# A change to a kernel

A Trainium2 kernel in raw Bass. Each change is traced through the code before it is run; then its result is given, and at the end why.

## The inputs

The reference program's inputs, by name, type and shape:

~~~text
r_dense_features: float32 [512, 128]
ids: int32 [512, 26]
tbl_0: float32 [1250, 128]
tbl_1: float32 [1000, 128]
tbl_2: float32 [1250, 128]
tbl_3: float32 [1250, 128]
tbl_4: float32 [12500, 128]
tbl_5: float32 [1250, 128]
tbl_6: float32 [125000, 128]
tbl_7: float32 [1000, 128]
tbl_8: float32 [12500, 128]
tbl_9: float32 [1250, 128]
tbl_10: float32 [1250, 128]
tbl_11: float32 [1250, 128]
tbl_12: float32 [12500, 128]
tbl_13: float32 [1000, 128]
tbl_14: float32 [12500, 128]
tbl_15: float32 [12500, 128]
tbl_16: float32 [1000, 128]
tbl_17: float32 [12500, 128]
tbl_18: float32 [1250, 128]
tbl_19: float32 [1000, 128]
tbl_20: float32 [1250, 128]
tbl_21: float32 [1000, 128]
tbl_22: float32 [12500, 128]
tbl_23: float32 [1000, 128]
tbl_24: float32 [1250, 128]
tbl_25: float32 [1000, 128]
W_top1: float32 [607, 512]
b_top1: float32 [512]
W_top2: float32 [512, 256]
b_top2: float32 [256]
W_top3: float32 [256, 1]
~~~

## The kernel

This version passes the check below.

~~~python
from contextlib import ExitStack
import numpy as np
import concourse.bass as bass
from concourse import mybir
F32 = mybir.dt.float32
F32R = mybir.dt.float32r
I32 = mybir.dt.int32
ALU = mybir.AluOpType
ACT = mybir.ActivationFunctionType
TABLES = 26
FEATURES = TABLES + 1
SLOTS = 32
COLUMNS = 14
PAIR_PARTS = 4
HOT = (0, 2, 1, 7, 13, 16, 19, 21, 23, 25)
HOT_PARTS = (10, 10, 8, 8, 8, 8, 8, 8, 8, 8)
STEPS = ((0, 8, 2), (0, 0, 8), (1, 8, 2), (1, 0, 8)) + tuple((n, 0, 8) for n in range(2, len(HOT)))
STEP_PARTS = 8
GATHERED = tuple(i for i in range(TABLES) if i not in HOT)
UNIT, BLOCK = 32, 64
TOGETHER = 4
GROUPS = len(GATHERED) // TOGETHER
UNITS_PER_TILE = 4
GATHERS = UNITS_PER_TILE * GROUPS
TURN_EARLY = {4 + u: u for u in range(8)}
EARLY = len(TURN_EARLY)
WARM = (4, 4, 4, 2)
FEATURE_OF = (0, *(1 + i for i in HOT), *(1 + i for i in GATHERED))
def pair_places():
    for k in range(4):
        for g in range(SLOTS):
            for i in range(PAIR_PARTS):
                c = 4 * i + k
                if g >= FEATURES or c >= COLUMNS:
                    yield 32 * k + g, i, None, False
                elif c + 1 <= g <= c + 13:
                    yield 32 * k + g, i, (c, g), False
                elif c + COLUMNS < FEATURES and g != c + COLUMNS:
                    yield 32 * k + g, i, (min(g, c + COLUMNS), max(g, c + COLUMNS)), True
                else:
                    yield 32 * k + g, i, None, False
FREE_ROWS = ((27, 5, 0, 4), (59, 5, 0, 4), (91, 5, 0, 3), (123, 3, 0, 3), (64, 64, 3, 1))
def dense_places():
    return [(p, i) for row, rows, part, parts in FREE_ROWS for p in range(row, row + rows) for i in range(part, part + parts)]
def pieces():
    whole = [(n * BLOCK, BLOCK) for n in range(7)]
    return whole + [(7 * BLOCK, UNIT), (7 * BLOCK + UNIT, UNIT)]
PIECES = pieces()
def pieces_through(sample):
    return sum(first + count <= sample for first, count in PIECES)
def dlrm_program(nc, ids, gathered_tables, hot_ids, hot_tables, dense_t, w_pairs, w_again, w2, columns, last_rows, late_rows, y):
    dim, batch = dense_t.shape
    P = 128
    tiles, units, blocks = batch // P, batch // UNIT, batch // BLOCK
    tile_blocks, quads = P // BLOCK, BLOCK // 4
    hidden1, hidden2 = w_pairs.shape[2], w2.shape[1]
    n1, n2 = hidden1 // P, hidden2 // P
    n_hot = len(HOT)
    table_ring, ids_ring, unit_ring = 5, 4, 8
    n_steps = len(STEPS)
    hot_list = [(n, c) for n, (of, first, count) in enumerate(STEPS) for c in range(count)]
    act_share = [i for i, (n, c) in enumerate(hot_list) if c == 5]
    assert GROUPS == 4 and len(GATHERED) % TOGETHER == 0 and hidden1 == 512 and 1 + n_hot + len(GATHERED) == FEATURES
    with ExitStack() as ctx:
        def sbuf(name, shape, dt=F32):
            return ctx.enter_context(nc.sbuf_tensor(name, shape, dt))
        def psum(name, shape):
            return ctx.enter_context(nc.psum_tensor(name, shape, F32))
        def sem(name):
            return ctx.enter_context(nc.semaphore(name))
        ids_sb = sbuf("ids_sb", [P, tiles + 1, GATHERS], I32)
        row_at = sbuf("row_at", [P, tiles, GATHERS], I32)
        rows = sbuf("rows", [P, unit_ring, GROUPS, dim])
        dense_sb = sbuf("dense_sb", [P, batch])
        features_t = sbuf("features_t", [P, batch, SLOTS])
        pairs = sbuf("pairs", [P, 2, 2, PAIR_PARTS, P])
        late_sb = sbuf("late_sb", [P, PAIR_PARTS], I32)
        w_pairs_sb = sbuf("w_pairs_sb", [P, PAIR_PARTS, hidden1])
        w_again_sb = sbuf("w_again_sb", [P, PAIR_PARTS, hidden1])
        w2_sb = sbuf("w2_sb", [P, n1, hidden2])
        b1_sb = sbuf("b1_sb", [P, n1])
        last_rows_sb = sbuf("last_rows_sb", [P, 2, hidden2])
        hidden1_t = sbuf("hidden1_t", [P, n1, P])
        biased2 = sbuf("biased2", [P, hidden2])
        weighed2 = sbuf("weighed2", [P, 2, hidden2])
        ones = sbuf("ones", [1, P])
        y_columns = sbuf("y_columns", [P, tiles])
        y_rows = sbuf("y_rows", [tiles, P])
        ident = sbuf("ident", [P, P])
        row_ids = sbuf("row_ids", [P, 2, max(HOT_PARTS)])
        hot_ids_sb = sbuf("hot_ids_sb", [P, ids_ring, batch], I32)
        table_sb = sbuf("table_sb", [P, table_ring, STEP_PARTS * dim])
        table_hi = sbuf("table_hi", [P, 3, STEP_PARTS * dim], F32R)
        table_lo = sbuf("table_lo", [P, 3, STEP_PARTS * dim], F32R)
        distance = sbuf("distance", [P, 2, batch])
        one_hot = sbuf("one_hot", [P, 2, STEP_PARTS, batch], F32R)
        turn_ps = psum("turn_ps", [P, 2, 512])
        gram_ps = psum("gram_ps", [P, 2, quads, 2 * SLOTS])
        layer1_ps = psum("layer1_ps", [P, 512])
        layer2_ps = psum("layer2_ps", [P, 512])
        ids_in, dense_in, rows_found = sem("ids_in"), sem("dense_in"), sem("rows_found")
        hot_ids_in = [sem(f"hot_ids_in{n}") for n in range(n_hot)]
        hot_in = [sem(f"hot_in{n}") for n in range(n_steps)]
        weights_in, pair_weights_in = sem("weights_in"), sem("pair_weights_in")
        w_summed, start_zeroed = sem("w_summed"), sem("start_zeroed")
        ones_made = sem("ones_made")
        ident_zeroed, ident_made, row_ids_made = sem("ident_zeroed"), sem("ident_made"), sem("row_ids_made")
        hi_made, hi_banked, lo_made, distance_made = sem("hi_made"), sem("hi_banked"), sem("lo_made"), sem("distance_made")
        one_hot_dve, one_hot_act = sem("one_hot_dve"), sem("one_hot_act")
        step_used, hot_placed = sem("step_used"), sem("hot_placed")
        dense_joined = [sem(f"dense_joined{t}") for t in range(tiles)]
        rows_in = [sem(f"rows_in{u}") for u in range(units)]
        first_ids_in = sem("first_ids_in")
        last_rows_in = sem("last_rows_in")
        turned, placed = sem("turned"), sem("placed")
        dense_placed = sem("dense_placed")
        gram_done, pairs_act, pairs_dve, folded = sem("gram_done"), sem("pairs_act"), sem("pairs_dve"), sem("folded")
        layer1_done, layer1_out = sem("layer1_done"), sem("layer1_out")
        layer2_done, layer2_biased = sem("layer2_done"), sem("layer2_biased")
        y_out, y_turned, y_copied, y_stored = sem("y_out"), sem("y_turned"), sem("y_copied"), sem("y_stored")
        n_pair_loads, n_other_loads = 2, 4
        first_gathered = 1 + n_hot
        flat_features = features_t[:, :, :].rearrange("p b s -> p (b s)")
        def turned_at(u):
            return turn_ps[:, u % 2, :]
        def unit_columns(u):
            return features_t[:, u * UNIT:(u + 1) * UNIT, first_gathered:FEATURES]
        def turned_unit(u):
            return turned_at(u).rearrange("p (b s) -> p b s", s=TOGETHER * GROUPS)
        last_turned = turned_at(units)[:, 0:UNIT * TOGETHER].rearrange("p (b s) -> p b s", s=TOGETHER)
        def pair_block(n, j, k):
            count = len(range(k, COLUMNS, 4))
            first, size = PIECES[n]
            b, nq = first % P + j, size // 4
            at = 2 * COLUMNS * (j % 2)
            src = gram_ps[32 * j:32 * j + FEATURES, n % 2, 0:nq, at:at + 2 * COLUMNS].rearrange("p q (h c) -> p q h c", h=2)
            src = src[:, :, :, k:k + 4 * (count - 1) + 1:4].rearrange("p q h i -> p h i q")
            return pairs[32 * k:32 * k + FEATURES, first // P % 2, :, 0:count, b:b + 4 * (nq - 1) + 1:4], src
        def quadrants_of_act(n):
            return (0,) if n == 7 else (0, 1)
        def hot_bank(n):
            return gram_ps[:, (n + n_hot) % 2, 0:quads // 2, :].rearrange("p q c -> p (q c)")
        banks = [layer1_ps[:, :], layer2_ps[:, :], gram_ps[:, 0, quads // 2:, :].rearrange("p q c -> p (q c)")]
        banked = [(n, c, min(count - c, 4)) for n, (of, first, count) in enumerate(STEPS) for c in range(0, count, 4)]
        def banked_before(n):
            return len([at for at in banked if at[0] < n])
        def columns_of(c, count):
            return slice(c * dim, (c + count) * dim)
        def row_id(n, c):
            of, first, count = STEPS[n]
            return row_ids[:, int(HOT_PARTS[of] != STEP_PARTS), first + c:first + c + 1]
        def last_of_table(n):
            return n + 1 == n_steps or STEPS[n + 1][0] != STEPS[n][0]
        def steps_through(table):
            return len([at for at in STEPS if at[0] <= table])
        def one_hot_at(i):
            n, c = hot_list[i]
            return one_hot[:, n % 2, c, :]
        def parts_made(n, of_act):
            return len([i for i, (m, c) in enumerate(hot_list) if m < n and (i in act_share) == of_act])
        layer1_at = [layer1_ps[:, m * P:(m + 1) * P] for m in range(n1)]
        layer2_at = [layer2_ps[:, h * hidden2:(h + 1) * hidden2] for h in range(2)]
        spare = gram_ps[:, 1, quads // 2:quads // 2 + 2, :].rearrange("p q c -> p (q c)")
        last_layer1_at = [layer1_ps[:, 0:P], turn_ps[:, 0, 0:P], turn_ps[:, 1, 0:P], spare]
        y_rows_at = layer1_ps[0:tiles, P:2 * P]
        def table_of(n):
            of, first, count = STEPS[n]
            at = (sum(HOT_PARTS[:of]) + first) * dim
            return hot_tables[:, at:at + count * dim]
        with nc.Block() as block:
            @block.sync
            def _(sp):
                sp.dma_start(ids_sb[:, 0:2, :], ids[:, 0:2, :]).then_inc(first_ids_in, 16)
                for n, (of, first, count) in enumerate(STEPS):
                    if n == 2:
                        sp.wait_ge(hot_in[0], 16)
                    if of != STEPS[n - 1][0] or n == 0:
                        if of >= ids_ring:
                            sp.wait_ge(one_hot_dve, parts_made(steps_through(of - ids_ring), False))
                            sp.wait_ge(one_hot_act, parts_made(steps_through(of - ids_ring), True))
                        sp.dma_start(hot_ids_sb[:, of % ids_ring, :], hot_ids[of:of + 1, :].broadcast_to([P, batch])).then_inc(hot_ids_in[of], 16)
                    if n >= table_ring:
                        sp.wait_ge(lo_made, banked_before(n - table_ring + 1))
                    if n >= 2:
                        sp.dma_start(table_sb[:, n % table_ring, 0:count * dim], table_of(n)).then_inc(hot_in[n], 16)
                    if n == 3:
                        sp.dma_start(ids_sb[:, 2:, :], ids[:, 2:, :]).then_inc(ids_in, 16)
                sp.dma_start(dense_sb[:, :], dense_t).then_inc(dense_in, 16)
                sp.dma_start(w_pairs_sb[:, :, :], w_pairs).then_inc(pair_weights_in, 16)
                sp.dma_start(w_again_sb[:, :, :], w_again).then_inc(pair_weights_in, 16)
                sp.dma_start(w2_sb[:, :, :], w2.rearrange("(c p) n -> p c n", p=P)).then_inc(weights_in, 16)
                sp.dma_start(last_rows_sb[:, :, :], last_rows.broadcast_to([P, 2, hidden2])).then_inc(weights_in, 16)
                sp.dma_start(b1_sb[:, :], columns).then_inc(weights_in, 16)
                sp.dma_start(late_sb[:, :], late_rows).then_inc(weights_in, 16)
                def join_dense(t):
                    at = 0
                    for row, rows, part, parts in FREE_ROWS:
                        sp.dma_start(pairs[row:row + rows, t % 2, 0, part:part + parts, :],
                                     dense_t[at:at + rows * parts, t * P:(t + 1) * P].rearrange("(r i) b -> r i b", i=parts)
                                     ).then_inc(dense_joined[t], 16)
                        at += rows * parts
                sp.wait_ge(start_zeroed, 4)
                join_dense(0)
                join_dense(1)
                for t in range(tiles - 2):
                    sp.wait_ge(layer1_done, (t + 1) * n1)
                    join_dense(t + 2)
                sp.wait_ge(y_copied, 1)
                sp.dma_start(y.rearrange("(t p) o -> t (p o)", p=P), y_rows[:, :]).then_inc(y_stored, 16)
                sp.wait_ge(y_stored, 16)
            @block.gpsimd
            def _(pool):
                nc.gpsimd.memset(ident[:, :], 0.0).then_inc(ident_zeroed, 1)
                for kind, parts in enumerate((STEP_PARTS, max(HOT_PARTS))):
                    nc.gpsimd.iota(row_ids[:, kind, 0:parts], pattern=[[1, parts]], base=0, channel_multiplier=parts,
                                   allow_small_or_imprecise_dtypes=True).then_inc(row_ids_made, 1)
                pool.wait_ge(ident_zeroed, 1)
                nc.gpsimd.affine_select(out=ident[:, :], in_=ident[:, :], compare_op=ALU.not_equal, fill=1.0,
                                        base=0, pattern=[[-1, P]], channel_multiplier=1).then_inc(ident_made, 1)
                for t in range(tiles):
                    pool.wait_ge(rows_found, 1 + min(t, 1))
                    for h in range(UNITS_PER_TILE):
                        u = UNITS_PER_TILE * t + h
                        if unit_ring <= u < unit_ring + EARLY:
                            pool.wait_ge(step_used, [n for n, early in TURN_EARLY.items() if early == u - unit_ring][0] + 1)
                        elif u >= unit_ring + EARLY:
                            pool.wait_ge(turned, u - unit_ring - EARLY + 1)
                        for m in range(GROUPS):
                            at = h * GROUPS + m
                            pool.indirect_dma_start(rows[:, u % unit_ring, m, :], None, gathered_tables,
                                                    bass.IndirectOffsetOnAxis(ap=row_at[:, t, at:at + 1], axis=0)
                                                    ).then_inc(last_rows_in if t == tiles - 1 and at == GATHERS - 1
                                                               else rows_in[UNITS_PER_TILE * t + h], 16)
            @block.scalar
            def _(act):
                act.dma_start(table_sb[:, 0, 0:STEPS[0][2] * dim], table_of(0)).then_inc(hot_in[0], 16)
                act.dma_start(table_sb[:, 1, :], table_of(1)).then_inc(hot_in[1], 16)
                def place_unit(u):
                    if u >= EARLY:
                        act.wait_ge(turned, u - EARLY + 1)
                    else:
                        act.wait_ge(step_used, [n for n, early in TURN_EARLY.items() if early == u][0] + 1)
                    act.copy(unit_columns(u), turned_unit(u)).then_inc(placed, 1)
                def place_last_unit():
                    u, most = units - 1, TOGETHER * (GROUPS - 1)
                    act.wait_ge(turned, u - EARLY + 1)
                    act.copy(unit_columns(u)[:, :, 0:most], turned_unit(u)[:, :, 0:most]).then_inc(placed, 1)
                    act.wait_ge(turned, u - EARLY + 2)
                    act.copy(unit_columns(u)[:, :, most:], last_turned).then_inc(placed, 1)
                def act_part(n):
                    at = [hot_list[i][0] for i in act_share].index(n)
                    return at, act_share[at]
                def distance_part(n):
                    of = STEPS[n][0]
                    at, i = act_part(n)
                    act.wait_ge(hot_ids_in[of], 16)
                    if at >= 2:
                        act.wait_ge(one_hot_act, at - 1)
                    nc.scalar.activation(distance[:, at % 2, :], hot_ids_sb[:, of % ids_ring, :], ACT.Abs, scale=-1.0,
                                         bias=row_id(*hot_list[i])).then_inc(distance_made, 1)
                def one_hot_part(n):
                    at, i = act_part(n)
                    if n >= 2:
                        act.wait_ge(step_used, n - 1)
                    act.wait_ge(distance_made, at + 1)
                    nc.scalar.activation(one_hot_at(i), distance[:, at % 2, :], ACT.Relu, scale=-1.0,
                                         bias=1.0).then_inc(one_hot_act, 1)
                def high_part(n):
                    act.wait_ge(hot_in[n], 16)
                    if n >= 3:
                        act.wait_ge(step_used, n - 2)
                    own = columns_of(0, STEPS[n][2])
                    nc.scalar.activation(table_hi[:, n % 3, own], table_sb[:, n % table_ring, own], ACT.Copy).then_inc(hi_made, 1)
                def bank_high(n):
                    for at, (step, c, count) in enumerate(banked):
                        if step == n:
                            if at >= 3:
                                act.wait_ge(lo_made, at - 2)
                            act.wait_ge(hi_made, n + 1)
                            nc.scalar.activation(banks[at % 3][:, 0:count * dim], table_hi[:, n % 3, columns_of(c, count)].bitcast(F32),
                                                 ACT.Copy).then_inc(hi_banked, 1)
                def copy_whole(n):
                    of = STEPS[n][0]
                    act.wait_ge(step_used, n + 1)
                    for first, end in ((0, BLOCK), (BLOCK, batch)) if of == n_hot - 1 else ((0, batch),):
                        act.copy(features_t[:, first:end, 1 + of], hot_bank(of)[:, first:end]).then_inc(hot_placed, 1)
                high_part(0)
                bank_high(0)
                high_part(1)
                bank_high(1)
                act.wait_ge(row_ids_made, 2)
                distance_part(1)
                one_hot_part(1)
                high_part(2)
                bank_high(2)
                high_part(3)
                bank_high(3)
                for n in range(2, n_steps):
                    if STEPS[n][2] == STEP_PARTS:
                        one_hot_part(n)
                    if last_of_table(n - 1):
                        copy_whole(n - 1)
                    if n + 2 < n_steps:
                        high_part(n + 2)
                    if n + 1 < n_steps and STEPS[n + 1][2] == STEP_PARTS:
                        distance_part(n + 1)
                    if n + 2 < n_steps:
                        bank_high(n + 2)
                    if n - 1 in TURN_EARLY:
                        place_unit(TURN_EARLY[n - 1])
                copy_whole(n_steps - 1)
                place_unit(TURN_EARLY[n_steps - 1])
                def pairs_of_act(n, quadrants=(0, 1)):
                    act.wait_ge(gram_done, n + 1)
                    for j in quadrants:
                        for k in range(4):
                            last = act.copy(*pair_block(n, j, k))
                    if j == quadrants_of_act(n)[-1]:
                        last.then_inc(pairs_act, 1)
                def layer1_relu(t, at):
                    if t >= 1:
                        act.wait_ge(layer2_done, t)
                    for m in range(n1):
                        if t < tiles - 1:
                            act.wait_ge(layer1_done, (t + 1) * n1)
                        else:
                            act.wait_ge(layer1_done, t * n1 + m + 1)
                        nc.scalar.activation(hidden1_t[:, m, :], at[m], ACT.Relu, bias=b1_sb[:, m:m + 1]).then_inc(layer1_out, 1)
                act.wait_ge(weights_in, 16 * n_other_loads)
                pairs_of_act(0)
                pairs_of_act(1)
                place_unit(8)
                pairs_of_act(2)
                place_unit(9)
                layer1_relu(0, layer1_at)
                pairs_of_act(3)
                place_unit(10)
                pairs_of_act(4)
                place_unit(11)
                layer1_relu(1, layer1_at)
                pairs_of_act(5, (0,))
                place_unit(12)
                place_unit(13)
                pairs_of_act(5, (1,))
                pairs_of_act(6, (0,))
                place_unit(14)
                pairs_of_act(6, (1,))
                pairs_of_act(7, (0,))
                place_last_unit()
                layer1_relu(2, layer1_at)
                pairs_of_act(8)
                layer1_relu(tiles - 1, last_layer1_at)
                act.wait_ge(y_turned, 1)
                act.copy(y_rows[:, :], y_rows_at).then_inc(y_copied, 1)
            @block.vector
            def _(dve):
                nc.vector.memset(features_t[:, 0:batch // 2, FEATURES:SLOTS], 0.0).then_inc(start_zeroed, 1)
                dve.wait_ge(first_ids_in, 16)
                nc.vector.tensor_tensor(row_at[:, 0, :], ids_sb[:, 1, :], ids_sb[:, 0, :], ALU.add).then_inc(rows_found, 1)
                nc.vector.memset(features_t[:, batch // 2:, FEATURES:SLOTS], 0.0).then_inc(start_zeroed, 1)
                dve.wait_ge(row_ids_made, 2)
                def find_other_rows():
                    dve.wait_ge(ids_in, 16)
                    starts = ids_sb[:, 0:1, :].broadcast_to([P, tiles - 1, GATHERS])
                    nc.vector.tensor_tensor(row_at[:, 1:, :], ids_sb[:, 2:, :], starts, ALU.add).then_inc(rows_found, 1)
                def low_pieces(n, pieces):
                    for at in [at for at, (step, c, count) in enumerate(banked) if step == n][pieces]:
                        step, c, count = banked[at]
                        own = columns_of(c, count)
                        dve.wait_ge(hi_banked, at + 1)
                        nc.vector.tensor_tensor(table_lo[:, n % 3, own], table_sb[:, n % table_ring, own],
                                                banks[at % 3][:, 0:count * dim], ALU.subtract).then_inc(lo_made, 1)
                first_piece, second_piece = slice(0, 1), slice(1, None)
                for i, (n, c) in enumerate(hot_list):
                    of = STEPS[n][0]
                    if c == 0:
                        dve.wait_ge(hot_ids_in[of], 16)
                        if n >= 2:
                            dve.wait_ge(step_used, n - 1)
                    if i not in act_share:
                        nc.vector.tensor_scalar(one_hot_at(i), hot_ids_sb[:, of % ids_ring, :], row_id(n, c),
                                                None, ALU.is_equal).then_inc(one_hot_dve, 1)
                    if n == 0 and c == 1:
                        low_pieces(0, first_piece)
                    if n == 1 and c == 2:
                        low_pieces(1, first_piece)
                    if n == 1 and c == 4:
                        low_pieces(1, second_piece)
                    if n == 3 and c == 0:
                        find_other_rows()
                    if n == n_steps - 1 and c in (1, 4):
                        nc.vector.memset(pairs[:, c // 4, :, :, :], 0.0).then_inc(start_zeroed, 1)
                    if n + 1 < n_steps and n > 0:
                        if c == (7 if n == 1 else min(2, STEPS[n][2] - 1)):
                            low_pieces(n + 1, first_piece)
                        if c == (7 if n == 1 else min(6, STEPS[n][2] - 1)):
                            low_pieces(n + 1, second_piece)
                dve.wait_ge(dense_in, 16)
                nc.vector.tensor_copy(features_t[:, :, 0], dense_sb[:, :]).then_inc(dense_placed, 1)
                dve.wait_ge(pair_weights_in, 16 * n_pair_loads)
                for n in range(PAIR_PARTS):
                    nc.vector.tensor_tensor(w_pairs_sb[:, n, :], w_pairs_sb[:, n, :], w_again_sb[:, n, :], ALU.add).then_inc(w_summed, 1)
                def pairs_of_dve(n):
                    dve.wait_ge(gram_done, n + 1)
                    for j in [j for j in range(4) if j not in quadrants_of_act(n)]:
                        for k in range(4):
                            last = nc.vector.tensor_copy(*pair_block(n, j, k))
                    last.then_inc(pairs_dve, 1)
                def fold(n):
                    dve.wait_ge(pairs_act, n + 1)
                    dve.wait_ge(pairs_dve, n + 1)
                    first, size = PIECES[n]
                    dve.wait_ge(dense_joined[first // P], 16 * len(FREE_ROWS))
                    b = first % P
                    both = pairs[:, first // P % 2, :, :, b:b + size]
                    late = late_sb[:, :].rearrange("p (i o) -> p i o", o=1).broadcast_to([P, PAIR_PARTS, size])
                    nc.vector.copy_predicated(both[:, 0], late, both[:, 1]).then_inc(folded, 1)
                def score(t):
                    dve.wait_ge(layer2_done, t + 1)
                    biased = layer2_at[t % 2]
                    if t < tiles - 1:
                        nc.vector.tensor_tensor(biased2[:, :], layer2_at[t % 2], last_rows_sb[:, 0, :], ALU.add).then_inc(layer2_biased, 1)
                        dve.wait_ge(layer2_biased, t + 1)
                        biased = biased2[:, :]
                    nc.vector.scalar_tensor_tensor(weighed2[:, t % 2, :], biased, 0.0, last_rows_sb[:, 1, :], ALU.max, ALU.mult,
                                                   accum_out=y_columns[:, t:t + 1]).then_inc(y_out, 1)
                nc.vector.memset(ones[:, :], 1.0).then_inc(ones_made, 1)
                dve.wait_ge(weights_in, 16 * n_other_loads)
                pairs_of_dve(0)
                pairs_of_dve(1)
                fold(0)
                fold(1)
                pairs_of_dve(2)
                fold(2)
                pairs_of_dve(3)
                fold(3)
                score(0)
                pairs_of_dve(4)
                fold(4)
                pairs_of_dve(5)
                fold(5)
                score(1)
                pairs_of_dve(6)
                pairs_of_dve(7)
                fold(6)
                fold(7)
                pairs_of_dve(8)
                fold(8)
                score(2)
                score(3)
            @block.tensor
            def _(pe):
                def turn_unit(u):
                    if u >= 2:
                        pe.wait_ge(placed, u - 1)
                    pe.wait_ge(rows_in[u], 16 * GROUPS)
                    for m in range(GROUPS):
                        out = turned_unit(u)[:, :, m * TOGETHER:(m + 1) * TOGETHER].rearrange("p b s -> p s b")
                        last = nc.tensor.transpose(out, rows[:, u % unit_ring, m, :], ident[:, :])
                    if u >= EARLY:
                        last.then_inc(turned, 1)
                def turn_last_unit():
                    u = units - 1
                    pe.wait_ge(placed, u - 1)
                    pe.wait_ge(rows_in[u], 16 * (GROUPS - 1))
                    for m in range(GROUPS - 1):
                        out = turned_unit(u)[:, :, m * TOGETHER:(m + 1) * TOGETHER].rearrange("p b s -> p s b")
                        last = nc.tensor.transpose(out, rows[:, u % unit_ring, m, :], ident[:, :])
                    last.then_inc(turned, 1)
                    pe.wait_ge(placed, u)
                    pe.wait_ge(last_rows_in, 16)
                    nc.tensor.transpose(last_turned.rearrange("p b s -> p s b"), rows[:, u % unit_ring, GROUPS - 1, :], ident[:, :]).then_inc(turned, 1)
                def products(n):
                    first, size = PIECES[n]
                    if n < 2:
                        pe.wait_ge(dense_placed, 1)
                        pe.wait_ge(hot_placed, n_hot + n)
                    pe.wait_ge(placed, (first + size) // UNIT + (first + size == batch))
                    if n >= 2:
                        pe.wait_ge(pairs_act, n - 1)
                        pe.wait_ge(pairs_dve, n - 1)
                    for q in range(size // 4):
                        for h in range(2):
                            b = first + q * 4 + 2 * h
                            last = nc.tensor.matmul(gram_ps[64 * h:64 * h + SLOTS + FEATURES, n % 2, q, 0:4 * COLUMNS],
                                                    flat_features[:, b * SLOTS:b * SLOTS + SLOTS + FEATURES],
                                                    features_t[:, b:b + 2, 0:2 * COLUMNS], start=True, stop=True)
                    last.then_inc(gram_done, 1)
                def layer1_pairs(t, m, at):
                    pe.wait_ge(folded, pieces_through((t + 1) * P))
                    for i in range(PAIR_PARTS):
                        last = nc.tensor.matmul(at[m], w_pairs_sb[:, i, m * P:(m + 1) * P], pairs[:, t % 2, 0, i, :],
                                                start=(i == 0), stop=(i == PAIR_PARTS - 1))
                    last.then_inc(layer1_done, 1)
                def layer1(t, parts):
                    if t >= 1:
                        pe.wait_ge(layer1_out, t * n1)
                    for m in parts:
                        layer1_pairs(t, m, layer1_at)
                def layer2(t):
                    if t >= 1:
                        pe.wait_ge(layer2_biased, t)
                    for i in range(n1):
                        if t == tiles - 1:
                            pe.wait_ge(layer1_out, t * n1 + i + 1)
                        elif i == 0:
                            pe.wait_ge(layer1_out, (t + 1) * n1)
                        last = nc.tensor.matmul(layer2_at[t % 2], hidden1_t[:, i, :], w2_sb[:, i, :],
                                                start=(i == 0 and t < tiles - 1), stop=(i == n1 - 1))
                    last.then_inc(layer2_done, 1)
                def last_bias():
                    pe.wait_ge(layer2_biased, tiles - 1)
                    pe.wait_ge(weights_in, 16 * n_other_loads)
                    pe.wait_ge(ones_made, 1)
                    nc.tensor.matmul(layer2_at[(tiles - 1) % 2], ones[:, :], last_rows_sb[0:1, 0, :], start=True, stop=False)
                pe.wait_ge(ident_made, 1)
                for copies in WARM:
                    idents = ident[:, :].rearrange("p (o c) -> p o c", o=1).broadcast_to([P, copies, P])
                    nc.tensor.matmul(turn_ps[:, 1, 0:copies * P], ident[:, :], idents, start=True, stop=True)
                for i, (n, c) in enumerate(hot_list):
                    of, first, count = STEPS[n]
                    if c == STEP_PARTS - 2 and n in TURN_EARLY:
                        turn_unit(TURN_EARLY[n])
                    if c == 0 and of >= 2:
                        pe.wait_ge(hot_placed, of - 1)
                    if c == 0:
                        pe.wait_ge(hi_made, n + 1)
                    if c % 4 == 0:
                        pe.wait_ge(lo_made, banked.index((n, c, min(count - c, 4))) + 1)
                    if i in act_share:
                        pe.wait_ge(one_hot_act, act_share.index(i) + 1)
                    else:
                        pe.wait_ge(one_hot_dve, i + 1 - len([a for a in act_share if a < i]))
                    own = columns_of(c, 1)
                    begins, ends = n == 0 or of != STEPS[n - 1][0], last_of_table(n)
                    nc.tensor.matmul(hot_bank(of), table_hi[:, n % 3, own], one_hot_at(i),
                                     start=(begins and c == 0), stop=False)
                    last = nc.tensor.matmul(hot_bank(of), table_lo[:, n % 3, own], one_hot_at(i),
                                            start=False, stop=(ends and c == count - 1))
                    if c == count - 1:
                        last.then_inc(step_used, 1)
                products(0)
                products(1)
                turn_unit(8)
                products(2)
                turn_unit(9)
                pe.wait_ge(w_summed, PAIR_PARTS)
                layer1(0, (0, 1, 2, 3))
                products(3)
                turn_unit(10)
                layer2(0)
                products(4)
                layer1(1, (0, 1))
                turn_unit(11)
                layer1(1, (2, 3))
                products(5)
                turn_unit(12)
                layer2(1)
                turn_unit(13)
                products(6)
                turn_unit(14)
                layer1(2, (0,))
                products(7)
                layer1(2, (1, 2))
                turn_last_unit()
                layer1(2, (3,))
                products(8)
                layer2(2)
                for m in range(n1):
                    layer1_pairs(tiles - 1, m, last_layer1_at)
                last_bias()
                layer2(tiles - 1)
                pe.wait_ge(y_out, tiles)
                nc.tensor.transpose(y_rows_at, y_columns[:, :], ident[:, :]).then_inc(y_turned, 1)
def kernel(**inputs):
    import numpy as _np
    import concourse.bacc as _bacc
    from concourse import mybir as _mybir
    from concourse.bass_utils import run_bass_kernel_spmd as _run
    nc = _bacc.Bacc("TRN2", target_bir_lowering=False, num_devices=1)
    arrays = {}
    def give(name, a):
        a = _np.ascontiguousarray(a)
        arrays[f"in_{name}"] = a
        return nc.dram_tensor(f"in_{name}", a.shape, _mybir.dt.from_np(a.dtype), kind="ExternalInput").ap()
    w1 = _np.asarray(inputs["W_top1"])
    dim = inputs["r_dense_features"].shape[1]
    pair_row = {}
    for a in range(FEATURES):
        for b in range(a + 1, FEATURES):
            pair_row[a, b] = dim + len(pair_row)
    w_pairs = _np.zeros((128, PAIR_PARTS, w1.shape[1]), w1.dtype)
    late_rows = _np.zeros((128, PAIR_PARTS), _np.int32)
    for p, i, pair, late in pair_places():
        late_rows[p, i] = late
        if pair is not None:
            w_pairs[p, i] = w1[pair_row[tuple(sorted(FEATURE_OF[s] for s in pair))]]
    w_again = _np.zeros_like(w_pairs)
    for d, (p, i) in enumerate(dense_places()):
        w_pairs[p, i] = w1[d]
        w_again[p, i] = w1[dim + len(pair_row) + d]
    columns = _np.asarray(inputs["b_top1"]).reshape(-1, 128).T
    last_rows = _np.stack([_np.asarray(inputs[n]).reshape(-1) for n in ("b_top2", "W_top3")])[None]
    tables = [_np.asarray(inputs[f"tbl_{i}"]) for i in range(TABLES)]
    ids = _np.asarray(inputs["ids"])
    by_unit = ids[:, list(GATHERED)].reshape(-1, UNITS_PER_TILE, UNIT, GROUPS, TOGETHER)
    by_unit = by_unit.transpose(4, 2, 0, 1, 3).reshape(128, -1, UNITS_PER_TILE * GROUPS)
    starts = _np.cumsum([0] + [tables[i].shape[0] for i in GATHERED])[:-1].astype(_np.int32)
    unit_starts = _np.tile(_np.repeat(starts.reshape(GROUPS, TOGETHER).T, UNIT, axis=0), UNITS_PER_TILE)
    table_starts = unit_starts.astype(_np.int32)
    hot_tables = []
    for i, parts in zip(HOT, HOT_PARTS):
        padded = _np.zeros((128 * parts, dim), w1.dtype)
        padded[:tables[i].shape[0]] = tables[i]
        hot_tables.append(padded.reshape(128, parts * dim))
    args = [
        give("ids", _np.concatenate([table_starts[:, None], by_unit], axis=1)),
        give("gathered_tables", _np.concatenate([tables[i] for i in GATHERED])),
        give("hot_ids", ids.T[list(HOT)]),
        give("hot_tables", _np.concatenate(hot_tables, axis=1)),
        give("dense_t", _np.asarray(inputs["r_dense_features"]).T),
        give("w_pairs", w_pairs),
        give("w_again", w_again),
        give("w2", inputs["W_top2"]),
        give("columns", columns),
        give("last_rows", last_rows),
        give("late_rows", late_rows),
    ]
    y = nc.dram_tensor("y", (inputs["ids"].shape[0], 1), _mybir.dt.float32, kind="ExternalOutput").ap()
    dlrm_program(nc, *args, y)
    r = _run(nc, [arrays], core_ids=[0])
    return r.results[0]["y"]
~~~

## The check

Each version is built for the chip and then run in the instruction-level simulator with its race detector on. The run must end, and the outputs must be finite and agree with the reference within bounds. A version can fail by a data race, a semaphore race, a deadlock, NaN or inf, wrong values, a read of memory that it has not written, or a refusal by the build. The simulator fills memory that was never written with NaN and refuses most reads of bytes that still belong to an earlier tile.

## Change 1, to the kernel above

~~~diff
--- before.py
+++ after.py
@@ -24,7 +24,8 @@
 GATHERS = UNITS_PER_TILE * GROUPS
 TURN_EARLY = {4 + u: u for u in range(8)}
 EARLY = len(TURN_EARLY)
-WARM = (4, 4, 4, 2)
+WARM = (4, 2)
+SPREAD = 2
 FEATURE_OF = (0, *(1 + i for i in HOT), *(1 + i for i in GATHERED))
 def pair_places():
     for k in range(4):
@@ -48,7 +49,7 @@
 PIECES = pieces()
 def pieces_through(sample):
     return sum(first + count <= sample for first, count in PIECES)
-def dlrm_program(nc, ids, gathered_tables, hot_ids, hot_tables, dense_t, w_pairs, w_again, w2, columns, last_rows, late_rows, y):
+def dlrm_program(nc, ids, gathered_tables, hot_ids, hot_tables, dense_t, w_pairs, w_dense, w2, columns, last_rows, late_rows, y):
     dim, batch = dense_t.shape
     P = 128
     tiles, units, blocks = batch // P, batch // UNIT, batch // BLOCK
@@ -76,7 +77,8 @@
         pairs = sbuf("pairs", [P, 2, 2, PAIR_PARTS, P])
         late_sb = sbuf("late_sb", [P, PAIR_PARTS], I32)
         w_pairs_sb = sbuf("w_pairs_sb", [P, PAIR_PARTS, hidden1])
-        w_again_sb = sbuf("w_again_sb", [P, PAIR_PARTS, hidden1])
+        w_dense_sb = sbuf("w_dense_sb", [P, 2, hidden1])
+        w_dense_sum = sbuf("w_dense_sum", [P, hidden1])
         w2_sb = sbuf("w2_sb", [P, n1, hidden2])
         b1_sb = sbuf("b1_sb", [P, n1])
         last_rows_sb = sbuf("last_rows_sb", [P, 2, hidden2])
@@ -94,15 +96,19 @@
         table_lo = sbuf("table_lo", [P, 3, STEP_PARTS * dim], F32R)
         distance = sbuf("distance", [P, 2, batch])
         one_hot = sbuf("one_hot", [P, 2, STEP_PARTS, batch], F32R)
+        first_hot_sb = hot_ids_sb[0:SPREAD, ids_ring - 1, :]
+        first_hot = dense_sb[0:SPREAD, :]
         turn_ps = psum("turn_ps", [P, 2, 512])
         gram_ps = psum("gram_ps", [P, 2, quads, 2 * SLOTS])
         layer1_ps = psum("layer1_ps", [P, 512])
         layer2_ps = psum("layer2_ps", [P, 512])
         ids_in, dense_in, rows_found = sem("ids_in"), sem("dense_in"), sem("rows_found")
         hot_ids_in = [sem(f"hot_ids_in{n}") for n in range(n_hot)]
+        first_hot_in, first_hot_made = sem("first_hot_in"), sem("first_hot_made")
+        ids_spread, ids_copied = sem("ids_spread"), sem("ids_copied")
         hot_in = [sem(f"hot_in{n}") for n in range(n_steps)]
         weights_in, pair_weights_in = sem("weights_in"), sem("pair_weights_in")
-        w_summed, start_zeroed = sem("w_summed"), sem("start_zeroed")
+        w_summed, w_joined, start_zeroed = sem("w_summed"), sem("w_joined"), sem("start_zeroed")
         ones_made = sem("ones_made")
         ident_zeroed, ident_made, row_ids_made = sem("ident_zeroed"), sem("ident_made"), sem("row_ids_made")
         hi_made, hi_banked, lo_made, distance_made = sem("hi_made"), sem("hi_banked"), sem("lo_made"), sem("distance_made")
@@ -161,6 +167,7 @@
         layer1_at = [layer1_ps[:, m * P:(m + 1) * P] for m in range(n1)]
         layer2_at = [layer2_ps[:, h * hidden2:(h + 1) * hidden2] for h in range(2)]
         spare = gram_ps[:, 1, quads // 2:quads // 2 + 2, :].rearrange("p q c -> p (q c)")
+        spare_whole = gram_ps[:, 1, quads // 2:, :].rearrange("p q c -> p (q c)")
         last_layer1_at = [layer1_ps[:, 0:P], turn_ps[:, 0, 0:P], turn_ps[:, 1, 0:P], spare]
         y_rows_at = layer1_ps[0:tiles, P:2 * P]
         def table_of(n):
@@ -174,7 +181,9 @@
                 for n, (of, first, count) in enumerate(STEPS):
                     if n == 2:
                         sp.wait_ge(hot_in[0], 16)
-                    if of != STEPS[n - 1][0] or n == 0:
+                    if of >= SPREAD and of != STEPS[n - 1][0]:
+                        if of == ids_ring - 1:
+                            sp.wait_ge(first_hot_made, 1)
                         if of >= ids_ring:
                             sp.wait_ge(one_hot_dve, parts_made(steps_through(of - ids_ring), False))
                             sp.wait_ge(one_hot_act, parts_made(steps_through(of - ids_ring), True))
@@ -185,9 +194,10 @@
                         sp.dma_start(table_sb[:, n % table_ring, 0:count * dim], table_of(n)).then_inc(hot_in[n], 16)
                     if n == 3:
                         sp.dma_start(ids_sb[:, 2:, :], ids[:, 2:, :]).then_inc(ids_in, 16)
+                sp.wait_ge(ids_spread, SPREAD)
                 sp.dma_start(dense_sb[:, :], dense_t).then_inc(dense_in, 16)
                 sp.dma_start(w_pairs_sb[:, :, :], w_pairs).then_inc(pair_weights_in, 16)
-                sp.dma_start(w_again_sb[:, :, :], w_again).then_inc(pair_weights_in, 16)
+                sp.dma_start(w_dense_sb[:, :, :], w_dense).then_inc(pair_weights_in, 16)
                 sp.dma_start(w2_sb[:, :, :], w2.rearrange("(c p) n -> p c n", p=P)).then_inc(weights_in, 16)
                 sp.dma_start(last_rows_sb[:, :, :], last_rows.broadcast_to([P, 2, hidden2])).then_inc(weights_in, 16)
                 sp.dma_start(b1_sb[:, :], columns).then_inc(weights_in, 16)
@@ -199,9 +209,16 @@
                                      dense_t[at:at + rows * parts, t * P:(t + 1) * P].rearrange("(r i) b -> r i b", i=parts)
                                      ).then_inc(dense_joined[t], 16)
                         at += rows * parts
-                sp.wait_ge(start_zeroed, 4)
+                sp.wait_ge(start_zeroed, 1 + tiles)
                 join_dense(0)
                 join_dense(1)
+                sp.wait_ge(pair_weights_in, 16 * n_pair_loads)
+                sp.wait_ge(w_summed, 1)
+                at = 0
+                for row, rows, part, parts in FREE_ROWS:
+                    for i in range(parts):
+                        sp.dma_start(w_pairs_sb[row:row + rows, part + i, :], w_dense_sum[at:at + rows, :]).then_inc(w_joined, 16)
+                        at += rows
                 for t in range(tiles - 2):
                     sp.wait_ge(layer1_done, (t + 1) * n1)
                     join_dense(t + 2)
@@ -233,6 +250,7 @@
                                                                else rows_in[UNITS_PER_TILE * t + h], 16)
             @block.scalar
             def _(act):
+                act.dma_start(first_hot_sb, hot_ids[0:SPREAD, :]).then_inc(first_hot_in, 16)
                 act.dma_start(table_sb[:, 0, 0:STEPS[0][2] * dim], table_of(0)).then_inc(hot_in[0], 16)
                 act.dma_start(table_sb[:, 1, :], table_of(1)).then_inc(hot_in[1], 16)
                 def place_unit(u):
@@ -253,7 +271,10 @@
                 def distance_part(n):
                     of = STEPS[n][0]
                     at, i = act_part(n)
-                    act.wait_ge(hot_ids_in[of], 16)
+                    if of < SPREAD:
+                        act.wait_ge(ids_copied, of + 1)
+                    else:
+                        act.wait_ge(hot_ids_in[of], 16)
                     if at >= 2:
                         act.wait_ge(one_hot_act, at - 1)
                     nc.scalar.activation(distance[:, at % 2, :], hot_ids_sb[:, of % ids_ring, :], ACT.Abs, scale=-1.0,
@@ -286,6 +307,9 @@
                         act.copy(features_t[:, first:end, 1 + of], hot_bank(of)[:, first:end]).then_inc(hot_placed, 1)
                 high_part(0)
                 bank_high(0)
+                for of in range(SPREAD):
+                    act.wait_ge(ids_spread, of + 1)
+                    act.copy(hot_ids_sb[:, of, :], turn_ps[:, of, :]).then_inc(ids_copied, 1)
                 high_part(1)
                 bank_high(1)
                 act.wait_ge(row_ids_made, 2)
@@ -354,10 +378,15 @@
                 act.copy(y_rows[:, :], y_rows_at).then_inc(y_copied, 1)
             @block.vector
             def _(dve):
-                nc.vector.memset(features_t[:, 0:batch // 2, FEATURES:SLOTS], 0.0).then_inc(start_zeroed, 1)
+                nc.vector.memset(pairs[:, :, :, :, :], 0.0).then_inc(start_zeroed, 1)
+                dve.wait_ge(first_hot_in, 16)
+                nc.vector.tensor_copy(first_hot, first_hot_sb).then_inc(first_hot_made, 1)
                 dve.wait_ge(first_ids_in, 16)
                 nc.vector.tensor_tensor(row_at[:, 0, :], ids_sb[:, 1, :], ids_sb[:, 0, :], ALU.add).then_inc(rows_found, 1)
-                nc.vector.memset(features_t[:, batch // 2:, FEATURES:SLOTS], 0.0).then_inc(start_zeroed, 1)
+                def zero_slots(piece):
+                    of = slice(piece * P, (piece + 1) * P)
+                    nc.vector.memset(features_t[:, of, FEATURES:SLOTS], 0.0).then_inc(start_zeroed, 1)
+                zero_slots(0)
                 dve.wait_ge(row_ids_made, 2)
                 def find_other_rows():
                     dve.wait_ge(ids_in, 16)
@@ -371,25 +400,27 @@
                         nc.vector.tensor_tensor(table_lo[:, n % 3, own], table_sb[:, n % table_ring, own],
                                                 banks[at % 3][:, 0:count * dim], ALU.subtract).then_inc(lo_made, 1)
                 first_piece, second_piece = slice(0, 1), slice(1, None)
+                low_pieces(0, first_piece)
                 for i, (n, c) in enumerate(hot_list):
                     of = STEPS[n][0]
                     if c == 0:
-                        dve.wait_ge(hot_ids_in[of], 16)
+                        if of < SPREAD:
+                            dve.wait_ge(ids_copied, of + 1)
+                        else:
+                            dve.wait_ge(hot_ids_in[of], 16)
                         if n >= 2:
                             dve.wait_ge(step_used, n - 1)
                     if i not in act_share:
                         nc.vector.tensor_scalar(one_hot_at(i), hot_ids_sb[:, of % ids_ring, :], row_id(n, c),
                                                 None, ALU.is_equal).then_inc(one_hot_dve, 1)
-                    if n == 0 and c == 1:
-                        low_pieces(0, first_piece)
+                    if (n, c) in ((1, 3), (1, 6), (3, 0)):
+                        zero_slots(1 + ((1, 3), (1, 6), (3, 0)).index((n, c)))
                     if n == 1 and c == 2:
                         low_pieces(1, first_piece)
                     if n == 1 and c == 4:
                         low_pieces(1, second_piece)
                     if n == 3 and c == 0:
                         find_other_rows()
-                    if n == n_steps - 1 and c in (1, 4):
-                        nc.vector.memset(pairs[:, c // 4, :, :, :], 0.0).then_inc(start_zeroed, 1)
                     if n + 1 < n_steps and n > 0:
                         if c == (7 if n == 1 else min(2, STEPS[n][2] - 1)):
                             low_pieces(n + 1, first_piece)
@@ -398,8 +429,7 @@
                 dve.wait_ge(dense_in, 16)
                 nc.vector.tensor_copy(features_t[:, :, 0], dense_sb[:, :]).then_inc(dense_placed, 1)
                 dve.wait_ge(pair_weights_in, 16 * n_pair_loads)
-                for n in range(PAIR_PARTS):
-                    nc.vector.tensor_tensor(w_pairs_sb[:, n, :], w_pairs_sb[:, n, :], w_again_sb[:, n, :], ALU.add).then_inc(w_summed, 1)
+                nc.vector.tensor_tensor(w_dense_sum[:, :], w_dense_sb[:, 0, :], w_dense_sb[:, 1, :], ALU.add).then_inc(w_summed, 1)
                 def pairs_of_dve(n):
                     dve.wait_ge(gram_done, n + 1)
                     for j in [j for j in range(4) if j not in quadrants_of_act(n)]:
@@ -516,7 +546,11 @@
                 pe.wait_ge(ident_made, 1)
                 for copies in WARM:
                     idents = ident[:, :].rearrange("p (o c) -> p o c", o=1).broadcast_to([P, copies, P])
-                    nc.tensor.matmul(turn_ps[:, 1, 0:copies * P], ident[:, :], idents, start=True, stop=True)
+                    nc.tensor.matmul(spare_whole[:, 0:copies * P], ident[:, :], idents, start=True, stop=True)
+                pe.wait_ge(first_hot_made, 1)
+                for of in range(SPREAD):
+                    nc.tensor.matmul(turn_ps[:, of, :], ident[0:SPREAD, of:of + 1].broadcast_to([SPREAD, P]), first_hot,
+                                     start=True, stop=True).then_inc(ids_spread, 1)
                 for i, (n, c) in enumerate(hot_list):
                     of, first, count = STEPS[n]
                     if c == STEP_PARTS - 2 and n in TURN_EARLY:
@@ -544,7 +578,7 @@
                 turn_unit(8)
                 products(2)
                 turn_unit(9)
-                pe.wait_ge(w_summed, PAIR_PARTS)
+                pe.wait_ge(w_joined, 16 * sum(parts for row, rows, part, parts in FREE_ROWS))
                 layer1(0, (0, 1, 2, 3))
                 products(3)
                 turn_unit(10)
@@ -595,10 +629,11 @@
         late_rows[p, i] = late
         if pair is not None:
             w_pairs[p, i] = w1[pair_row[tuple(sorted(FEATURE_OF[s] for s in pair))]]
-    w_again = _np.zeros_like(w_pairs)
-    for d, (p, i) in enumerate(dense_places()):
-        w_pairs[p, i] = w1[d]
-        w_again[p, i] = w1[dim + len(pair_row) + d]
+    order, at = [], 0
+    for row, rows, part, parts in FREE_ROWS:
+        order += [at + r * parts + i for i in range(parts) for r in range(rows)]
+        at += rows * parts
+    w_dense = _np.stack([w1[:dim][order], w1[dim + len(pair_row):][order]], axis=1)
     columns = _np.asarray(inputs["b_top1"]).reshape(-1, 128).T
     last_rows = _np.stack([_np.asarray(inputs[n]).reshape(-1) for n in ("b_top2", "W_top3")])[None]
     tables = [_np.asarray(inputs[f"tbl_{i}"]) for i in range(TABLES)]
@@ -620,7 +655,7 @@
         give("hot_tables", _np.concatenate(hot_tables, axis=1)),
         give("dense_t", _np.asarray(inputs["r_dense_features"]).T),
         give("w_pairs", w_pairs),
-        give("w_again", w_again),
+        give("w_dense", w_dense),
         give("w2", inputs["W_top2"]),
         give("columns", columns),
         give("last_rows", last_rows),
~~~

### Trace

1. Hunks in order.
 - `WARM` becomes `(4, 2)`; `SPREAD = 2` is new.
 - `w_again_sb` gives way to `w_dense_sb` [P,2,512] and `w_dense_sum` [P,512].
 - `first_hot_sb` is an alias of `hot_ids_sb` slot 3, partitions 0:2; `first_hot` is an alias of `dense_sb` partitions 0:2.
 - New semaphores: `first_hot_in`, `first_hot_made`, `ids_spread`, `ids_copied`, `w_joined`.
 - `spare_whole` names the bank `gram_ps[:, 1, 8:, :]`.
 - SP: no broadcast load for tables 0 and 1, waits before slot 3 and before `dense_sb`, a `start_zeroed` total of `1 + tiles`, and a loop of weight joins.
 - ACT: one load into `first_hot_sb`, two copies from `turn_ps` to `hot_ids_sb`, a changed wait in `distance_part`.
 - DVE: `pairs` zeroed first, a cast copy, four `zero_slots`, `low_pieces(0, ...)` moved up, one weight add.
 - PE: warm-up in `spare_whole`, two spreading matmuls, a wait on `w_joined`.
 - Host: `order` and `w_dense`.

2. Warm-up bank. With BLOCK 64, `quads` is 16, so `gram_ps` holds 2×16×64 fp32, which is four banks. `gram_ps[:, 1, 8:, :]` is 512 fp32, exactly one. `hot_bank` uses `0:quads // 2` and `banks[2]` uses half 0, so nobody else touches this bank before `products(1)`, also on PE with `start=True`. Widths of 512 and 256 fit one bank. This place is closed.

3. Who writes the bytes of `first_hot`? ACT issues `act.dma_start(first_hot_sb, hot_ids[0:SPREAD, :]).then_inc(first_hot_in, 16)`. DVE has `dve.wait_ge(first_hot_in, 16)` and then casts int32 to fp32 into `dense_sb[0:2]`, raising `first_hot_made` to 1. PE waits for 1. Both matmul rows are written, so the product with a zero of `ident` cannot bring in NaN.

4. Spreading operands. For `of` 0 the stationary is `ident[0:2, 0:1]` broadcast to [2,128]: row 0 is ones, row 1 zeros. The moving operand is [2,512] and the output [128,512] in `turn_ps[:, 0, :]`, one bank of 2 KiB. Every partition gets table 0's ids; for `of` 1 those of table 1 land in bank 1. All operands are fp32 in SBUF with start partition 0, and output goes to PSUM. An id times one plus zero is a whole number far below 2^24, so ACT's `act.copy` into int32 keeps it. The step of zero is a free-dimension step, as in the moving `idents`; the partition dimension steps one row.

5. Can ACT read the bank while PE writes it? ACT waits `ids_spread` 1 for bank 0 and 2 for bank 1, increments attached to the matmuls. While ACT reads bank 0, PE may write bank 1, a different bank. The next PE writer of bank 0 is `turn_unit(0)` at n=4; by then PE has waited on `one_hot_dve` values that follow `dve.wait_ge(ids_copied, of + 1)`. For bank 1, `turn_unit(1)` at n=5 follows step 2, whose DVE parts waited `ids_copied` 2. Ordered.

6. Readers of slots 0 and 1. DVE at n=0 and n=1 waits `ids_copied` 1; at n=2 and 3 it waits 2. `distance_part(1)` waits 1 and `distance_part(3)` waits 2, covering even ACT's read of its own write. `row_id` is covered by `row_ids_made` 2 on both engines.

7. Reuse of the slots. SP skips n=0 to 3 (`of >= SPREAD` fails). At n=4 it loads table 2 into slot 2, untouched so far. At n=5 table 3 goes to slot 3 after `first_hot_made` 1, so the cast copy has read its rows. At n=6 table 4 goes to slot 0 after all one-hots of steps 0 and 1: `parts_made(2, False)` is 9 and `parts_made(2, True)` is 1. The ACT part was preceded by its `distance`, hence by the ACT copy. Does `dense_sb` get overwritten early? `sp.wait_ge(ids_spread, SPREAD)` precedes that load, and covers both the PE reads and the earlier DVE write.

8. Deadlock at the start. ACT runs `high_part(0)`, `bank_high(0)`, then waits for PE; PE waits `ident_made` and `first_hot_made`; DVE reaches the cast after one memset and a load wait. DVE's `low_pieces(0, first_piece)` needs `hi_banked` 1, given before ACT's wait on PE. DVE then waits `ids_copied` 1, which needs only PE. `bank_high(1)` uses entries 1 and 2, below the `at >= 3` wait; `bank_high(2)` starts at entry 3 and needs `lo_made` 1, already reached. SP at n=2 waits on an ACT load. No cycle.

9. Zeroing. `start_zeroed` gets one from `pairs`, one from `zero_slots(0)`, and one each at (1,3), (1,6), (3,0): five, equal to `1 + tiles` with 4 tiles. None of these is in `act_share`-skipped control flow, since the test stands outside that `if`. The slices cover 0:128 to 384:512. `join_dense` writes `pairs` only after 5. ACT's pair copies follow `gram_done`, which follows `dense_placed`, issued by DVE far after the memsets. PE's reads of slots 27:32 hang on the same signal; the Trainium skill says the VectorE queue is strict FIFO. The full `pairs` view has four contiguous free dimensions, and the SBUF page gives an operand a 4-D layout with partitions carried apart, so it can be encoded.

10. Weight layout. `FREE_ROWS` gives 20+20+15+9+64 = 128 positions. Host order for the first group is i outer, r inner: position `at + i*5 + r` holds dense row `at + r*4 + i`. The SP loop copies five rows per i to partitions 27:32, part i, advancing `at` by 5. `join_dense` places dense row `r*4 + i` at the same spot. The last group has one part of 64 rows at part 3, also matching. `w1` rows come from `[:dim]` and from after the pair rows, as the sum of two terms did earlier.

11. Weight order. DVE waits `pair_weights_in` 32, adds, raises `w_summed` to 1. SP waits for both, so the base load of `w_pairs_sb` has landed before rows are overwritten. The joins number 4+4+3+3+1 = 15, total 240, and PE waits exactly 240, the full sum, so no partial count can satisfy it. The targets are disjoint. PE's reads of the other rows follow SP's wait. SP reaches the joins before any wait on `layer1_done`, so PE's wait at `layer1(0, ...)` is served. SBUF shrinks: 8 KiB leaves, 6 KiB arrives.

12. Weighing. Every moved wait has a counterpart and every count agrees. The riskiest new access is ACT's copy from `turn_ps` into `hot_ids_sb`, closed by `act.wait_ge(ids_spread, of + 1)` before it and `ids_copied` after it. A remaining doubt is a build refusal of the zero-step stationary or the five-dimension memset, which nothing printed supports. The version is expected to pass.

Verdict before the run: it passes the check (chance of passing: 85 in 100).

### Result

The version passed the check. It also gave the right result on a Trainium2 chip.

## Why change 1 passed

A near version failed with a data race:

~~~text
PsumBankConflict: PSUM bank conflict (core 0): DVE READ(turn_ps) and the earlier Activation READ(turn_ps) both use PSUM bank 0, partitions 0-31, and nothing orders them: the earlier instruction is Activation instruction #6 and engine DVE is only synchronized with Activation instructions through #5.
Prior Instruction I-367 : ACT TensorCopy wait:S[ids_spread]>=1 out=[dt.int32@hot_ids_sb_set:[[2048, 128], [1, 512]]] in=[dt.float32@turn_ps_set:[[1024, 128], [1, 512]]]  update:S[ids_copied]++1
[cut]
~~~

From that version to this one:

~~~diff
--- before.py
+++ after.py
@@ -401,10 +401,9 @@
                                                 banks[at % 3][:, 0:count * dim], ALU.subtract).then_inc(lo_made, 1)
                 first_piece, second_piece = slice(0, 1), slice(1, None)
+                low_pieces(0, first_piece)
                 for i, (n, c) in enumerate(hot_list):
                     of = STEPS[n][0]
                     if c == 0:
-                        if n == 0:
-                            dve.wait_ge(ids_spread, 1)
-                        elif of < SPREAD:
+                        if of < SPREAD:
                             dve.wait_ge(ids_copied, of + 1)
                         else:
@@ -412,9 +411,6 @@
                         if n >= 2:
                             dve.wait_ge(step_used, n - 1)
-                    if i == 0:
-                        low_pieces(0, first_piece)
                     if i not in act_share:
-                        found = turn_ps[:, 0, :] if n == 0 else hot_ids_sb[:, of % ids_ring, :]
-                        nc.vector.tensor_scalar(one_hot_at(i), found, row_id(n, c),
+                        nc.vector.tensor_scalar(one_hot_at(i), hot_ids_sb[:, of % ids_ring, :], row_id(n, c),
                                                 None, ALU.is_equal).then_inc(one_hot_dve, 1)
                     if (n, c) in ((1, 3), (1, 6), (3, 0)):
~~~

The place most likely to break is PSUM bank 0 of `turn_ps`, where PE spreads table 0's ids and from which ACT copies them.

In this version only ACT reads that result: `act.copy(hot_ids_sb[:, of, :], turn_ps[:, of, :])`, behind `act.wait_ge(ids_spread, of + 1)`. DVE reads the SBUF copy, behind `dve.wait_ge(ids_copied, of + 1)`.

In the near version, DVE at n == 0 waited for `ids_spread` 1, not for `ids_copied`, and read `found = turn_ps[:, 0, :]`. That single increment released both engines. The message names the earlier ACT TensorCopy I-367, which waits `ids_spread` >= 1, and says DVE is synchronized with Activation only through #5, so #6 is unordered. The DVE instruction is not named in the printed part; it is likely a step 0 `tensor_scalar`.

The rule comes from the message and from the Trainium skill's PSUM page: two engines may not access one bank and quadrant at once, reads against reads included.

PE's later write to bank 0, `turn_unit(0)` at n = 4, follows one-hots that waited on `ids_copied`. The other new sharing also holds: slot 3 waits `first_hot_made`, the `dense_sb` load waits `ids_spread` 2, and PE waits for all 15 joins, 240.

The trace in hindsight. The forecast was right. Step 6 decided it, with step 12: all DVE and ACT readers of slots 0 and 1 follow `ids_copied`. Step 5 asked only about PE against ACT on `turn_ps`; that DVE no longer reads the bank follows from step 6's readers.

Step 8 is false in one clause: "needs `lo_made` 1, already reached". Nothing ahead of `bank_high(2)` on ACT waits for `lo_made`, so the value may still be pending there. It is certain to arrive, because `low_pieces(0, first_piece)` needs only `hi_banked` 1, and the no-cycle result stands.

The other counts recompute: 9 and 1 one-hot parts, 5 zeroings, 128 dense places, 240 join increments.

The result settles step 12's doubts: the build took the zero-step stationary and the `pairs` memset.

To carry over. When a change lets a second engine read a PSUM result directly, check that the two readers, if they share a bank and quadrant, are ordered against each other: one producer semaphore that releases both leaves two reads of the same bank and quadrant unordered, which counts as a bank conflict.
